# A change to a kernel

A Trainium2 kernel in raw Bass. Each change is traced through the code before it is run; then its result is given, and at the end why.

## The inputs

From the reference program:

~~~python
kernel_name = 'mk_seq_postln_d1_jaxref_r8_41ce86'
_drawn_inputs = setup_inputs
def setup_inputs(seed: int=0):
    np.random.seed(seed)
    _w = jnp.asarray
    def _L0_attn_setup():
        import jax, jax.numpy as jnp
        import numpy as np
        HEADS = 16
        DIM_HEAD = 64
        B, T, C = (4, 256, 128)
        def apply_rope(x):
            d = x.shape[-1]
            seq_len = x.shape[1]
            inv_freq = 1.0 / 10000.0 ** (jnp.arange(0, d, 2, dtype=jnp.float32) / d)
            pos = jnp.arange(seq_len, dtype=jnp.float32)
            ang = pos[:, None] * inv_freq[None, :]
            sin = jnp.sin(ang)[None]
            cos = jnp.cos(ang)[None]
            x1, x2 = (x[..., 0::2], x[..., 1::2])
            rot = jnp.stack([x1 * cos - x2 * sin, x1 * sin + x2 * cos], axis=-1)
            return rot.reshape(x.shape)
        key = jax.random.key(seed)
        ks = jax.random.split(key, 6)
        inner = HEADS * DIM_HEAD
        w = 0.02
        return {'x': jax.random.normal(ks[0], (B, T, C), dtype=jnp.float32), 'Wq': jax.random.normal(ks[1], (C, inner), dtype=jnp.float32) * w, 'Wk': jax.random.normal(ks[2], (C, inner), dtype=jnp.float32) * w, 'Wv': jax.random.normal(ks[3], (C, inner), dtype=jnp.float32) * w, 'Wo': jax.random.normal(ks[4], (inner, C), dtype=jnp.float32) * w, 'bo': jnp.zeros((C,), dtype=jnp.float32)}
    _L0_attn_in = _L0_attn_setup()
    def _L0_ffn_setup():
        import jax, jax.numpy as jnp
        import numpy as np
        B, S, H, E, K, I = (4, 256, 128, 8, 2, 512)
        GATE_EPS = 1e-06
        LN_EPS = 1e-05
        key = jax.random.key(seed)
        k0, k1, k2, k3 = jax.random.split(key, 4)
        x = jax.random.normal(k0, (B, S, H), jnp.float32)
        gate_w = jax.random.normal(k1, (E, H), jnp.float32) * np.float32(np.sqrt(2.0 / (H + E)))
        expert_bias = jnp.zeros((E,), jnp.float32)
        w_up = jax.random.normal(k2, (E, I, H), jnp.float32) * np.float32(np.sqrt(2.0 / (H + I)))
        w_down = jax.random.normal(k3, (E, H, I), jnp.float32) * np.float32(np.sqrt(2.0 / (H + I)))
        return {'x': x, 'gate_w': gate_w, 'expert_bias': expert_bias, 'w_up': w_up, 'w_down': w_down}
    _L0_ffn_in = _L0_ffn_setup()
    _d = {'L0_attn_x': _L0_attn_in['x'], 'L0_attn_Wq': _L0_attn_in['Wq'], 'L0_attn_Wk': _L0_attn_in['Wk'], 'L0_attn_Wv': _L0_attn_in['Wv'], 'L0_attn_Wo': _L0_attn_in['Wo'], 'L0_attn_bo': _L0_attn_in['bo'], 'L0_ffn_gate_w': _L0_ffn_in['gate_w'], 'L0_ffn_expert_bias': _L0_ffn_in['expert_bias'], 'L0_ffn_w_up': _L0_ffn_in['w_up'], 'L0_ffn_w_down': _L0_ffn_in['w_down']}
    _x0 = _d['L0_attn_x']
    _d['L0_attn_x'] = jax.random.normal(jax.random.fold_in(jax.random.key(seed), 1), (8, 512, 128), dtype=_x0.dtype)
    del _x0
    return _d
def setup_inputs(seed=0):
    import zlib
    import numpy as np
    out = dict(_drawn_inputs(seed))
    spreads = {'L0_attn_bo': (0.0, 0.1), 'L0_ffn_expert_bias': (0.0, 0.1)}
    factors = {'L0_attn_Wq': 8.0, 'L0_attn_Wk': 8.0}
    for name, (base, spread) in spreads.items():
        noise = np.random.default_rng([zlib.crc32(name.encode()), seed]).standard_normal(out[name].shape)
        drawn = base * np.exp(spread * noise) if base else spread * noise
        out[name] = jnp.asarray(drawn.astype(out[name].dtype))
    for name, factor in factors.items():
        out[name] = (out[name] * factor).astype(out[name].dtype)
    return out
~~~

## The kernel

This version passes the check below. Parts that the changes do not touch are left out, as marked.

~~~python
import concourse.bass as bass
from concourse import mybir
from contextlib import ExitStack
F32 = mybir.dt.float32
F32R = mybir.dt.float32r
ALU = mybir.AluOpType
ACT = mybir.ActivationFunctionType
AX = mybir.AxisListType
P = 128
B, T, C = 8, 512, 128
D = 64
HEADS = 16
PAIRS = HEADS // 2
E, I = 8, 512
QB = T // P
NT = B * QB
IB = I // P
UNITS = B * PAIRS
BLK = 2 * QB
ORDER = [(0, 3), (1, 3), (0, 2), (1, 2), (0, 0), (1, 0), (0, 1), (1, 1)]
GROUPS = [[3], [2, 0], [1]]
FIRST_OF = [0, 2, 6]
DONE_BY = [2, 6, 8]
VS = 4
VBLOCKS = B * PAIRS // VS * QB
K = 2
TILES = (B * T * K + E * (P - 1)) // P + 1
# ... lines 28 to 34 stand in the diff
EARLY = (KNOWN * T * K - E * (P - 1)) // P
EARLY -= EARLY % GROUP
AB_SEGMENTS, LATE_SEGMENTS = 2 * E, 4 * E
COMPLETE = [EARLY + E] * FRONT + [EARLY + 2 * E] * (KNOWN - FRONT) + [TILES - E, TILES]
BIG = 2.0 ** 20
ROW = C + 2
LN_EPS = 1e-5
# ... lines 42 to 65 stand in the diff
NEWTON = 3
NEG = -3.0e38
HUGE = 3.0e38
def build_block(nc, xT_h, x_h, wqk_h, wv_h, wo_h, bo_h, cos_h, sin_h, gate_h, ebias_h, wup_h, wdown_h, xrows, yrows, out_h):
    ctx = ExitStack()
    with ctx:
        def sb(name, shape, dtype=F32):
            return ctx.enter_context(nc.sbuf_tensor(name, shape, dtype))
        def ps(name, shape=(P, 512)):
            return ctx.enter_context(nc.psum_tensor(name, list(shape), F32))
        def sem(name):
            return ctx.enter_context(nc.semaphore(name))
# ... lines 78 to 81 left out
        bo_t = sb("bo_t", [P, C])
        gate_t = sb("gate_t", [P, E])
        ebias_t = sb("ebias_t", [P, E])
# ... lines 85 to 99 stand in the diff
        wqk = sb("wqk", [P, PAIRS // 2, 2, 4 * P], F32R)
        wv_parts = sb("wv_parts", [P, 2, PAIRS * P], F32R)
        wo = [sb(f"wo{i}", [P, C]) for i in range(2)]
# ... lines 103 to 108 left out
        q_cos, q_rot, k_cos, k_rot = (shared[:, 2 * QB * VS * P + PAIRS * P + i * T:2 * QB * VS * P + PAIRS * P + i * T + T] for i in range(4))
# ... lines 110 to 119 left out
        mv = sb("mv", [P, QB, 2])
        rstd, var_eps, root_t = (sb(n, [P, QB]) for n in ("rstd", "var_eps", "root_t"))
# ... lines 122 to 134 left out
        pay = [sb(f"pay{i}", [P, QB, K, ROW]) for i in range(2)]
# ... lines 136 to 138 left out
        offset = sb("offset", [P, E])
# ... lines 140 to 146 stand in the diff
        table_e = sb("table_e", [2, TILES], I32)
        table_r = sb("table_r", [2, TILES], I32)
        tile_expert, tile_row = table_e[0:1, :], table_r[1:2, :]
        pad_at = sb("pad_at", [1, E], I32)
        wdown = sb("wdown", [P, E * IB, C])
        xt = [sb(f"xt{i}", [P, ROW])[:, :] for i in range(8)]
        xt += [t[:, i * ROW:i * ROW + ROW] for t, n in ((cos_t, 3), (sin_t, 3), (qT[1], 2)) for i in range(n)]
        xT = [sb(f"xT{i}", [P, P]) for i in range(4)]
        w_tile = [sb(f"w_tile{i}", [P, I]) for i in range(2)] + [qT[0], kT[0]]
# ... lines 156 to 163 stand in the diff
        sd2 = sb("sd2", [P, 2, NT])
        rstd2 = sb("rstd2", [P, 2, NT])
        shift2 = sb("shift2", [P, 2, NT])
        SB = [ps(f"SB{i}") for i in range(4)]
        TB = ps("TB", (P, 2, 512))
        AB = ps("AB")
# ... lines 170 to 176 stand in the diff
        wv_high, wv_split = sem("wv_high"), sem("wv_split")
        wqk_in = [sem(f"wqk_in{i}") for i in range(PAIRS // 2)]
# ... lines 179 to 181 left out
        pool_set = sem("pool_set")
# ... lines 183 to 190 left out
        y_read = sem("y_read")
# ... lines 192 to 200 left out
        refined, x1_ready = sem("refined"), sem("x1_ready")
        pay_copied, x1_kept = sem("pay_copied"), sem("x1_kept")
# ... lines 203 to 206 left out
        rows_sent = [sem(f"rows_sent{i}") for i in range(3)]
        pad_set, pads_ready, pads_sent = sem("pad_set"), sem("pads_ready"), sem("pads_sent")
        spare_sent = sem("spare_sent")
        tables_ready = sem("tables_ready")
        steps_set = sem("steps_set")
# ... lines 212 to 218 stand in the diff
        down_done, y_ready = sem("down_done"), sem("y_ready")
        y_turn = sem("y_turn")
        ys_sent = [sem(f"ys_sent{i}") for i in range(XT)]
        y_in = [sem(f"y_in{i}") for i in range(B)]
        y_summed = sem("y_summed")
        summed, spaced = sem("summed"), sem("spaced")
        counted = sem("counted")
        gathered1, gathered2 = sem("gathered1"), sem("gathered2")
# ... lines 227 to 234 stand in the diff
            flat = PT[b // 4][:, :, :, :].rearrange("p h b q -> p (h b q)")
            n = QB * K * C
            return flat[:, (b % 4) * n:(b % 4 + 1) * n].rearrange("p (t c) -> p t c", t=QB)
        block = ctx.enter_context(nc.Block())
        def wait(eng, semaphore, count):
            if not isinstance(count, int) or count > 0:
                eng.wait_ge(semaphore, count)
# ... lines 242 to 246 left out
        def tiles(eng, emit, late=None):
            for t in range(TILES):
                if t == EARLY and late is not None:
                    late()
                emit(t, t % XT, t == 0, t == TILES - 1)
        def values(engine, table, at, n, limit):
            return nc.values_load_multi_w_load_instructions(table[0:1, bass.ds(at, n)], engines=[engine], min_val=0, max_val=limit)[1]
# ... lines 254 to 260 stand in the diff
        def prefix(engine, done, n, dst):
# ... lines 262 to 268 left out
        def _(sp):
            def attention_loads(u, p, n, batch, first, last):
# ... lines 271 to 278 left out
                if n == 0 and not last_batch(batch):
                    wait(sp, x_high, batch)
                    wait(sp, x_split, batch)
                    if batch == 1:
                        sp.wait_ge(v_proj, 3 * QB)
                    sp.dma_start(x_next[:, :], xT_h[:, bass.ds(batch * T + T, T)]).then_inc(x_next_in, 16)
                wait(sp, y_done, u - 1)
                sp.dma_start(wo[p][:, :], wo_h[bass.ds((u % PAIRS) * P, P), :]).then_inc(wo_in[p], 16)
# ... lines 287 to 289 left out
                    load_x(batch + 1)
# ... lines 291 to 299 stand in the diff
                        sp.wait_ge(pv_done, UNITS - VS)
                    if 4 in UP_AT[u]:
                        sp.wait_ge(wv_split, 2)
                    if 6 in UP_AT[u]:
                        sp.wait_ge(q_ready, UNITS)
# ... lines 305 to 310 left out
            def load_x(b):
                rows = x_h.rearrange("(t p) c -> p t c", p=P)
                sp.dma_start(x_acc[:, b * QB:b * QB + QB, :], rows[:, b * QB:b * QB + QB, :]).then_inc(x_in, 16)
            def load_up(e):
                sp.dma_start(wup[:, e * I:e * I + I], wup_h[:, e * I:e * I + I]).then_inc(w_in, 16)
            def copy_rows(b):
                sp.wait_ge(x1_ready, (QB + 1) * (b + 1))
                sp.dma_start(pay[b % 2][:, :, 1, 0:C], pay[b % 2][:, :, 0, 0:C]).then_inc(pay_copied, 16)
                sp.dma_start(x_acc[:, b * QB:b * QB + QB, :], pay[b % 2][:, :, 0, 0:C]).then_inc(x1_kept, 16)
# ... lines 320 to 326 stand in the diff
                    sp.wait_ge(ys_sent[s], 16 * ((COMPLETE[b] - s + XT - 1) // XT))
                y_v = yrows[Y0:Y0 + B * T * K, :].rearrange("(t p k) c -> p t (k c)", p=P, k=K)
                sp.dma_start(y_buf(b), y_v[:, QB * b:QB * b + QB, :]).then_inc(y_in[b], 16)
            def send_pad(e):
# ... lines 331 to 337 stand in the diff
                sp.wait_ge(pads_sent, 16 * E)
                sp.wait_ge(tables_ready, 2)
            def tile_loads(t, s, first, last):
                if t == LAST_COPY:
                    copy_rows(B - 1)
                if t in LAST_PADS:
                    send_pad(LAST_PADS.index(t))
                if t == 8:
                    sp.wait_ge(scored, BLK * UNITS)
# ... lines 347 to 364 stand in the diff
        def _(pool):
            nc.gpsimd.memset(ident[:, :], 0.0).then_inc(pool_set, 1)
# ... lines 367 to 381 stand in the diff
                                    base=0, pattern=[[-1, P]], channel_multiplier=1).then_inc(pool_set, 1)
            nc.gpsimd.affine_select(out=causal[:, T - P:T], in_=causal[:, T - P:T], compare_op=ALU.is_ge, fill=NEG,
                                    base=0, pattern=[[-1, P]], channel_multiplier=1).then_inc(pool_set, 1)
            pool.wait_ge(consts_in, 16 * 5)
            def rotate_q(u, p):
                pool.wait_ge(q_read, u + 1)
                nc.gpsimd.tensor_tensor(q_rot, q_rot, sin_t[:, :], ALU.mult).then_inc(q_mul, 1)
                wait(pool, scored, BLK * (u - 1))
                pool.wait_ge(q_mul, u + 1)
                nc.gpsimd.tensor_tensor(qT[p][:, :], q_cos, q_rot, ALU.add).then_inc(q_ready, 1)
            def rotate_k(u, p):
                pool.wait_ge(k_read, u + 1)
                nc.gpsimd.tensor_tensor(k_rot, k_rot, sin_t[:, :], ALU.mult).then_inc(k_mul, 1)
# ... lines 395 to 397 left out
            def split_weights(i):
# ... lines 399 to 401 left out
                nc.gpsimd.tensor_tensor(wqk[:, i, 1, :], w_stage[i][:, :], wqk[:, i, 0, :], ALU.subtract).then_inc(w_split, 1)
            def split_values(i):
# ... lines 404 to 407 left out
                nc.gpsimd.tensor_tensor(wv_parts[:, 1, half], wv[:, half], wv_parts[:, 0, half], ALU.subtract).then_inc(wv_split, 1)
            def norm_tile(b, i):
                if i == 0:
                    pool.wait_ge(refined, NEWTON * 3 * (b + 1))
                    wait(pool, rows_sent[b % 2], 16 * QB * K * (b // 2))
# ... lines 413 to 419 stand in the diff
                name_rows(b)
            def rows_ready(b):
                pool.wait_ge(routed, ROUTE * b + SLOTS)
                pool.wait_ge(pay_copied, 16 * (b + 1))
            def send_row(b, choice):
                i, k = choice // K, choice % K
                nc.gpsimd.indirect_dma_start(
                    out=xrows, out_offset=bass.IndirectOffsetOnAxis(ap=slot[b % 2][:, k, i:i + 1], axis=0),
                    in_=pay[b % 2][:, i, k, :], in_offset=None).then_inc(sent(b), 16)
            def split_x(batch, u):
                pool.wait_ge(x_high, batch + 1)
                nc.gpsimd.tensor_tensor(x_lo[(batch + 1) % 2][:, :], x_next[:, :], x_hi[(batch + 1) % 2][:, :],
                                        ALU.subtract).then_inc(x_split, 1)
# ... lines 433 to 443 left out
            def done(ins):
                steps[0] += 1
                ins.then_inc(counted, 1)
                pool.wait_ge(counted, steps[0])
# ... lines 448 to 452 left out
            def count_front():
                pool.wait_ge(routed, ROUTE * FRONT)
# ... lines 455 to 461 stand in the diff
                whole(full, -1.0)
                done(nc.gpsimd.tensor_tensor(held[:, :], begun[:, :], full[:, :], ALU.subtract))
# ... lines 464 to 475 left out
            def attention(u, p, n, batch, first, last):
# ... lines 477 to 499 left out
                if 2 <= u < 2 + PAIRS // 2:
                    pool.wait_ge(q_ready, u + 3)
# ... lines 502 to 513 stand in the diff
            rows_ready(B - 2)
            u = UNITS - 1
            for choice, (step, count) in enumerate((
                    (maxed, BLK * u), (maxed, BLK * UNITS), (exped, BLK * UNITS), (pt_ready, 3 * u + 3), (pv_done, UNITS),
# ... lines 518 to 552 stand in the diff
                nc.gpsimd.tensor_tensor(f_acc[:, QB * b:QB * b + QB, :], y[:, :, 0:C], y[:, :, C:K * C],
                                        ALU.add).then_inc(y_summed, 1)
# ... lines 555 to 566 stand in the diff
        def _(pe):
            def project(bank, n, which, batch):
                at = (n % 2) * 2 * P + which * P
# ... lines 570 to 787 left out
            def route_last(t):
                b = B - 1
                if t == LAST_TURN:
                    transpose_x1(b, None)
                if t == LAST_LOGITS:
                    logits(b, None)
                if t == LAST_RANK:
                    pe.wait_ge(routed, ROUTE * b + LOGITS_READ)
                    rank(b, None)
                if t == LAST_TABLE + 6:
                    turn_places(1, route_bank(b))
            def ffn(t, s, first, last):
# ... lines 800 to 806 stand in the diff
# ... lines 807 to 816 left out
        def _(act):
# ... lines 818 to 894 left out
            def ffn(t, s, first, last):
# ... lines 896 to 903 left out
                if t == LAST_PICK + 1:
# ... lines 905 to 937 stand in the diff
            def done(ins):
                steps[0] += 1
                ins.then_inc(chain, 1)
                dve.wait_ge(chain, steps[0])
            swap = [i ^ 1 for i in range(32)]
            def rope_q(u):
                dve.wait_ge(q_proj, u + 1)
                wait(dve, q_ready, u)
# ... lines 946 to 961 left out
            def mask_max(u, j):
                h, qb = ORDER[j]
                group = [qb in members for members in GROUPS].index(True)
                n, at = (qb + 1) * P, 3 * P * GROUPS[group].index(qb)
# ... lines 966 to 970 left out
            def scale_y(u, p):
# ... lines 972 to 978 left out
                for h in range(2):
                    if h == 1:
                        dve.wait_ge(y_read, 2 * u + 1)
                    for i in range(QB):
                        tile = x_tile(u // PAIRS, i)
                        last = nc.vector.scalar_tensor_tensor(
# ... lines 985 to 1117 left out
            def find_places(of, limit, n, col):
                done(nc.vector.tensor_tensor(delta[:, 0:n], base[:, 1:n + 1], base[:, 0:n], ALU.subtract))
                done(nc.vector.tensor_scalar(past[:, 0:n], of[:, 0:n], col[:, :], None, ALU.is_le))
                nc.vector.tensor_tensor_reduce(out=delta[:, 0:n], in0=past[:, 0:n], in1=delta[:, 0:n], scale=1.0, scalar=0.0,
                                               op0=ALU.mult, op1=ALU.add, accum_out=places[:, 1:2])
                done(nc.vector.tensor_tensor_reduce(out=past[:, 0:n], in0=past[:, 0:n], in1=expert_step[:, 0:n], scale=1.0,
                                                    scalar=0.0, op0=ALU.mult, op1=ALU.add, accum_out=places[:, 0:1]))
                nc.vector.tensor_scalar(places[:, 1:2], places[:, 1:2], row_col[:, :], float(limit), ALU.add,
                                        ALU.min).then_inc(places_ready, 1)
# ... lines 1127 to 1156 left out
            def final_table(step):
# ... lines 1158 to 1165 left out
                    done(nc.vector.tensor_scalar(lengths(3), lengths(3), 0.0, None, ALU.max))
# ... lines 1167 to 1176 stand in the diff
                if first:
# ... lines 1178 to 1183 left out
                    dve.wait_ge(pool_set, POOL_SET)
# ... lines 1185 to 1225 left out
            def take_expert(t, e):
                wait(dve, up_done, t - AHEAD + 1)
                nc.vector.tensor_copy(w_tile[t % AHEAD][:, :], wup[:, bass.ds(e * I, I)]).then_inc(w_ready, 1)
            next_experts = []
            def route_last(t):
                b = B - 1
                if t == 0:
                    scale_y(UNITS - 1, 1)
                    normalize(b)
                if t in LAST_BEFORE:
                    count_late(LAST_BEFORE.index(t))
                if t == LAST_SEED:
                    seed_root(b)
                    refine_root(b, 0)
# ... lines 1240 to 1245 stand in the diff
                    read_logits(b)
                    shift_logits(b)
                if t == LAST_PICK + 1:
                    mark_first(b)
# ... lines 1250 to 1256 stand in the diff
                if t == LAST_PLACE:
# ... lines 1258 to 1273 stand in the diff
                    dve.wait_ge(w_in, 16 * 2 * E)
# ... lines 1275 to 1278 left out
                if t + AHEAD < TILES:
                    if t % GROUP == 0:
                        next_experts[:] = experts(t + AHEAD, GROUP)
# ... lines 1282 to 1289 stand in the diff
                dve.wait_ge(gathered1, b + 1)
# ... lines 1291 to 1302 stand in the diff
                last.then_inc(added, 1)
            def stats_half(b):
                dve.wait_ge(added, b + 1)
                for i in range(QB * b, QB * b + QB):
                    last = nc.vector.bn_stats(st2[:, 1, i, :], f_acc[:, i, :])
                last.then_inc(gathered2, 1)
                dve.wait_ge(gathered2, b + 1)
# ... lines 1310 to 1337 stand in the diff
    ang = (np.arange(T, dtype=np.float32)[None, :] * inv_freq[:, None]).astype(np.float32)
# ... lines 1339 to 1342 left out
def kernel(**inputs):
# ... lines 1344 to 1350 left out
    arrays = {
# ... lines 1352 to 1362 left out
        "wdown": a["ffn_w_down"].reshape(E, C, IB, P).transpose(3, 0, 2, 1).reshape(P, E * IB, C),
    }
# ... lines 1365 to 1371 stand in the diff
    r = run_bass_kernel_spmd(nc, [arrays], core_ids=[0])
    return r.results[0]["out_0"].reshape(B, T, C)
~~~

## The check

Each version is built for the chip and then run in the instruction-level simulator with its race detector on. The run must end, and the outputs must be finite and agree with the reference within bounds. A version can fail by a data race, a semaphore race, a deadlock, NaN or inf, wrong values, a read of memory that it has not written, or a refusal by the build. The simulator fills memory that was never written with NaN and refuses most reads of bytes that still belong to an earlier tile. The race detector takes semaphore waits and drains, with what follows from them, as order. Queue order serves between TensorE's matmuls and transposes, except in the row-tile case below; on another engine it does not order a compute instruction's write after an earlier compute instruction's read, whatever the distance. It also counts as data races, when nothing orders them, two engines on one PSUM bank and 32-partition quadrant, reads included; two matmuls from different row tiles of one tiling mode into one bank and quadrant; and two Pool instructions in which different Q7 cores both read or both write the same 16 partitions, the cores being counted from each operand's start partition. A wait on an engine's compute instruction covers its earlier compute instructions. Most reads of SBUF or PSUM bytes last written under another tensor's name are refused, padding included.

## Change 1, to the kernel above

~~~diff
--- before.py
+++ after.py
@@ -28,7 +28,8 @@
 TILES += -TILES % 4
 REGION = B * T + P
 SPARE = E * REGION
-Y0 = TILES * P
+Y0 = 2 * E * P
+SPARES = SPARE + (E - 1) * P
 XT, GROUP = 16, 4
 FRONT = B // 2
 KNOWN = B - 2
@@ -42,24 +43,25 @@
 SEED, LOGITS_READ, SHIFTED, CHOSEN, RANKS_READ, SLOTS, ROUTE = 5, 6, 8, 19, 24, 32, 32
 HIGH_AT, SPLIT_AT = 1, 3
 STATS_AT, NORM_AT, TURN_AT, LOGITS_AT, PICK_AT, CHOOSE_AT, PLACE_AT = 1, 2, 3, 4, 5, 6, 7
-FRONT_AT, FULL_AT, SUMS_AT, EARLY_AT = (FRONT + 1) * PAIRS, UNITS - 6, UNITS - 5, UNITS - 2
+FRONT_AT, FULL_AT, SUMS_AT, EARLY_AT = (FRONT + 1) * PAIRS, UNITS - 4, UNITS - 3, UNITS - 2
 BIAS_AT = 3
 UP_AT = {58: (4,), 59: (5,), 60: (0, 1), 61: (2, 3), 62: (6, 7)}
-POOL_SET = 12
+POOL_SET = 11
 MAGIC = 1.5 * 2.0 ** 23
 STEPS_AT, STEPS_SET = 12, 4 + 2 * 4 + 1
 COUNTED_FRONT, COUNTED = 8, 8 + 9 + 4 + 5
 I32 = mybir.dt.int32
 BF16 = mybir.dt.bfloat16
-LAST_SEED, LAST_NORM, LAST_TURN, LAST_LOGITS, LAST_PICK, LAST_CHOOSE, LAST_RANK, LAST_PLACE, LAST_TABLE = 1, 2, 6, 7, 8, 11, 13, 15, 17
-LAST_COPY, LAST_BEFORE = 24, (3, 5, 6, 10)
-LAST_SENDS = (15, 16, 17, 18, 19, 20, 21, 22)
-LAST_PADS = (32, 33, 34, 35, 36, 37, 38, 39)
-META = 10
-SUM_AT = {0: 56, 1: 58, 2: 60, 3: 62, 4: 66, 5: 68}
-STATS2_AT = {0: 57, 1: 59, 2: 61, 3: 63, 4: 67, 5: 69}
-INSIDE = len(STATS2_AT)
-LATE_STATS_AT, SUM_ROOT_AT = {2: 6, 5: 7}, {3: 6, 6: 7}
+LAST_SEED, LAST_NORM, LAST_TURN, LAST_LOGITS, LAST_PICK, LAST_CHOOSE, LAST_RANK, LAST_PLACE, LAST_TABLE = 1, 3, 5, 6, 7, 10, 11, 14, 15
+LAST_COPY, LAST_BEFORE = 20, (5, 6, 9, 11)
+LAST_SENDS = (14, 15, 16, 17, 18, 19, 20, 21)
+LAST_PADS = (25, 26, 27, 28, 29, 30, 31, 32)
+LOAD_AT = {0: 63, 1: 64, 2: 65, 3: 66, 4: 71, 5: 71}
+SUM_AT = {0: 56, 1: 58, 2: 60, 3: 62}
+STATS2_AT = {0: 57, 1: 59, 2: 61, 3: 63}
+ROOT_AT, ROOT_REST_AT = 64, 65
+ADD_AT = {0: 66, 1: 67, 2: 68, 3: 68}
+HALF_AT = {0: 69, 1: 70, 2: 71, 3: 71}
 AHEAD = GROUP
 GATE_EPS = 1e-6
 ROOT_SEED = float(0x5F3759DF)
@@ -85,15 +87,14 @@
         order = sb("order", [P, E])
         before_t = sb("before_t", [P, P], BF16)
         ones_t = sb("ones_t", [P, P], BF16)
-        row_id = sb("row_id", [P, NT, K])
-        pad_id = sb("pad_id", [P, TILES])
+        row_id = sb("row_id", [P, NT, K], I32)
         tile_col, late_col, row_col = (sb(n, [P, 1]) for n in ("tile_col", "late_col", "row_col"))
         region_late = sb("region_late", [P, E])
         expert_step = sb("expert_step", [P, LATE_SEGMENTS + 1])
         eps_t, eps_sum, eps_half = (sb(n, [P, 1]) for n in ("eps_t", "eps_sum", "eps_half"))
         warm = sb("warm", [P, 1])
         region = sb("region", [P, E])
-        pad_rows = sb("pad_rows", [P, ROW])
+        pad_rows = sb("pad_rows", [P, ROW + 2 * E - 1])
         x_acc = sb("x_acc", [P, NT, C])
         x_next = sb("x_next", [P, T])
         x_hi, x_lo = ([sb(f"{n}{i}", [P, T], F32R) for i in range(2)] for n in ("x_hi", "x_lo"))
@@ -140,7 +141,7 @@
         sums = [sb(f"sums{i}", [P, LATE_SEGMENTS + LATE_SEGMENTS + 1]) for i in range(2)]
         starts = sb("starts", [P, LATE_SEGMENTS + 1])
         starts_ab = sb("starts_ab", [P, AB_SEGMENTS + 1])
-        first_row = sb("first_row", [P, LATE_SEGMENTS])
+        first_row = sb("first_row", [P, LATE_SEGMENTS + 1])
         base = sb("base", [P, LATE_SEGMENTS + 2])
         delta, past = (sb(n, [P, LATE_SEGMENTS + 1]) for n in ("delta", "past"))
         places = sb("places", [P, 2])
@@ -156,8 +157,8 @@
         hT = [sb(f"hT{i}", [P, I]) for i in range(2)] + [x_next]
         w_stage = [w_tile[0], w_tile[1], hT[0], hT[1]]
         ys = [sb(f"ys{i}", [P, C])[:, :] for i in range(4)] + [t[:, i * C:i * C + C] for t in (OT[0], OT[1], kT[1]) for i in range(4)]
-        y_row = sb("y_row", [P, XT], I32)
-        y_weight = sb("y_weight", [P, XT])
+        row_bits = sb("row_bits", [P, FRONT * QB], I32)
+        root_f = sb("root_f", [P, FRONT * QB])
         f_acc = Pr_all[:, :, :].rearrange("p b (n c) -> p (b n) c", c=C)
         st2 = sb("st2", [P, 2, NT, 6])
         mv2 = sb("mv2", [P, 2, NT, 2])
@@ -170,7 +171,7 @@
         OB = ps("OB")
         def v_bank(block):
             return [SB[3][:, :], TB[:, 0, :], TB[:, 1, :], OB[:, :]][block]
-        XB, HB, FB = [AB[:, 0:P], TB[:, 1, 0:P]], [SB[0], SB[1], SB[3]], [OB[:, 0:C], TB[:, 0, 0:C]]
+        XB, HB, FB = [AB[:, 0:P], TB[:, 1, 0:P]], SB[0:3], [OB[:, 0:C], TB[:, 0, 0:C]]
         consts_in = sem("consts_in")
         x_in = sem("x_in")
         x0_in, wv_in, x_next_in = sem("x0_in"), sem("wv_in"), sem("x_next_in")
@@ -212,7 +213,6 @@
         places_ready, places_turned = sem("places_ready"), sem("places_turned")
         w_in = sem("w_in")
         xt_in = [sem(f"xt_in{i}") for i in range(XT)]
-        meta_taken, row_taken = sem("meta_taken"), sem("row_taken")
         x_tr, xT_ready = sem("x_tr"), sem("xT_ready")
         up_done, gelu_done = sem("up_done"), sem("gelu_done")
         w_ready = sem("w_ready")
@@ -227,8 +227,10 @@
         var1, var2, root1, root2 = (sem(n) for n in ("var1", "var2", "root1", "root2"))
         inverted1, inverted2 = sem("inverted1"), sem("inverted2")
         added, factors_ready, normed2 = sem("added"), sem("factors_ready"), sem("normed2")
-        last_normed = sem("last_normed")
+        last_normed, end_normed = sem("last_normed"), sem("end_normed")
         out_sent = sem("out_sent")
+        def pad_row(i):
+            return pad_rows[:, i:i + ROW]
         def x_tile(b, i):
             return x_acc[:, bass.ds(b * QB + i, 1), :].rearrange("p a c -> p (a c)")
         def y_buf(b):
@@ -254,7 +256,7 @@
         def sent(b):
             return rows_sent[2] if b >= KNOWN else rows_sent[b % 2]
         def route_bank(b):
-            return SB[2] if b == B - 1 else AB
+            return SB[3] if b == B - 1 else AB
         ZERO = LATE_SEGMENTS
         def lengths(i):
             return sums[0][:, ZERO + 1 + E * i:ZERO + 1 + E * i + E]
@@ -291,9 +293,8 @@
                 if 1 <= u < 1 + E:
                     e = u - 1
                     sp.dma_start(wdown[:, e * IB:e * IB + IB, :], wdown_h[:, e * IB:e * IB + IB, :]).then_inc(w_in, 16)
-                if u == 1:
-                    sp.wait_ge(pad_set, 1)
-                    sp.dma_start(xrows[SPARE:SPARE + P, :], pad_rows[:, :]).then_inc(spare_sent, 16)
+                    sp.wait_ge(pad_set, 2)
+                    sp.dma_start(xrows[SPARE + e * P:SPARE + e * P + P, :], pad_row(E + e)).then_inc(spare_sent, 16)
                 if u in UP_AT:
                     sp.wait_ge(maxed, BLK * u + DONE_BY[0])
                     if 0 in UP_AT[u]:
@@ -320,7 +321,7 @@
             attention_units(attention_loads)
             for i in range(2):
                 sp.wait_ge(rows_sent[i], 16 * QB * K * KNOWN // 2)
-            sp.wait_ge(spare_sent, 16)
+            sp.wait_ge(spare_sent, 16 * E)
             sp.wait_ge(tables_ready, 1)
             def load_y(b):
                 for s in range(XT):
@@ -331,7 +332,7 @@
                 if e % GROUP == 0:
                     sp.wait_ge(pads_ready, 1)
                     pads[:] = values(mybir.EngineType.SP, pad_at, e, GROUP, SPARE)
-                sp.dma_start(xrows[bass.ds(pads[e % GROUP], P), :], pad_rows[:, :]).then_inc(pads_sent, 16)
+                sp.dma_start(xrows[bass.ds(pads[e % GROUP], P), :], pad_row(e)).then_inc(pads_sent, 16)
             pads = [None] * GROUP
             def last_rows():
                 sp.wait_ge(rows_sent[2], 16 * QB * K * (B - KNOWN))
@@ -347,18 +348,23 @@
                     sp.wait_ge(k_read, UNITS)
                     sp.wait_ge(k_mul, UNITS)
                 if t % GROUP == 0:
-                    rows[:] = values(mybir.EngineType.SP, tile_row, t, GROUP, SPARE)
+                    rows[:] = values(mybir.EngineType.SP, tile_row, t, GROUP, SPARES)
                 wait(sp, x_tr, t - XT + 1)
-                wait(sp, meta_taken, t - XT + 1)
+                wait(sp, ys_sent[s], 16 * (t // XT))
                 sp.dma_start(xt[s], xrows[bass.ds(rows[t % GROUP], P), :]).then_inc(xt_in[s], 16)
+                for b, at in LOAD_AT.items():
+                    if t == at:
+                        load_y(b)
             rows = [None] * GROUP
             tiles(sp, tile_loads, last_rows)
-            for b in range(B):
+            for b in range(KNOWN, B):
                 load_y(b)
             out_v = out_h.rearrange("(t p) c -> p t c", p=P)
             for b in range(B):
                 sp.wait_ge(normed2, b + 1)
                 sp.wait_ge(last_normed, b + 1)
+                if b == B - 1:
+                    sp.wait_ge(end_normed, 1)
                 sp.dma_start(out_v[:, QB * b:QB * b + QB, :], f_acc[:, QB * b:QB * b + QB, :]).then_inc(out_sent, 16)
             sp.wait_ge(out_sent, 16 * B)
         @block.gpsimd
@@ -367,15 +373,17 @@
             nc.gpsimd.memset(causal[:, :], 0.0).then_inc(pool_set, 1)
             nc.gpsimd.iota(order[:, :], pattern=[[-1, E]], base=E, channel_multiplier=0,
                            allow_small_or_imprecise_dtypes=True).then_inc(pool_set, 1)
-            nc.gpsimd.memset(pad_rows[:, :], 0.0).then_inc(pad_set, 1)
+            nc.gpsimd.memset(pad_rows[:, 0:C + 1], 0.0).then_inc(pad_set, 1)
+            nc.gpsimd.iota(pad_rows[:, C + 1:ROW + 2 * E - 1].bitcast(I32), pattern=[[P, 2 * E]], base=0,
+                           channel_multiplier=1).then_inc(pad_set, 1)
             nc.gpsimd.memset(before_t[:, :], 1.0).then_inc(pool_set, 1)
             nc.gpsimd.memset(ones_t[:, :], 1.0).then_inc(pool_set, 1)
             for dst, pattern, first, step in (
-                    (row_id[:, :, :], [[K * P, NT], [1, K]], Y0, K), (pad_id[:, :], [[P, TILES]], 0, 1),
+                    (row_id[:, :, :], [[K * P, NT], [1, K]], Y0, K),
                     (next_row, [[REGION, E]], 0, 0), (region[:, :], [[REGION, E]], 0, 0)):
                 nc.gpsimd.iota(dst, pattern=pattern, base=first, channel_multiplier=step,
                                allow_small_or_imprecise_dtypes=True).then_inc(pool_set, 1)
-            pool.wait_ge(pool_set, 9)
+            pool.wait_ge(pool_set, 8)
             nc.gpsimd.affine_select(out=before_t[:, :], in_=before_t[:, :], compare_op=ALU.is_gt, fill=0.0,
                                     base=0, pattern=[[1, P]], channel_multiplier=-1).then_inc(pool_set, 1)
             nc.gpsimd.affine_select(out=ident[:, :], in_=ident[:, :], compare_op=ALU.not_equal, fill=1.0,
@@ -413,7 +421,7 @@
                 nc.gpsimd.tensor_scalar(pay[b % 2][:, i, 0, 0:C], x_acc[:, b * QB + i, :], mv[:, i, 0:1], rstd[:, i:i + 1],
                                         ALU.subtract, ALU.mult).then_inc(x1_ready, 1)
             def name_rows(b):
-                nc.gpsimd.tensor_copy(pay[b % 2][:, :, :, C + 1], row_id[:, b * QB:b * QB + QB, :]).then_inc(x1_ready, 1)
+                nc.gpsimd.tensor_copy(pay[b % 2][:, :, :, C + 1].bitcast(I32), row_id[:, b * QB:b * QB + QB, :]).then_inc(x1_ready, 1)
             def norm_x1(b):
                 for i in range(QB):
                     norm_tile(b, i)
@@ -455,7 +463,7 @@
                 done(nc.gpsimd.memset(sums[0][:, 0:ZERO + 1], 0.0))
                 done(nc.gpsimd.memset(sums[1][:, 0:ZERO + 1], 0.0))
                 done(nc.gpsimd.memset(base[:, 0:1], 0.0))
-                done(nc.gpsimd.memset(base[:, LATE_SEGMENTS + 1:LATE_SEGMENTS + 2], BIG))
+                done(nc.gpsimd.memset(first_row[:, LATE_SEGMENTS:LATE_SEGMENTS + 1], float(SPARE - EARLY * P)))
                 whole(begun, 1.0)
             def count_full():
                 pool.wait_ge(routed, ROUTE * KNOWN)
@@ -502,12 +510,6 @@
                     split_weights(u - 2)
                 if 2 + PAIRS // 2 <= u < 4 + PAIRS // 2:
                     split_values(u - 2 - PAIRS // 2)
-            def take_meta(t):
-                s = t % XT
-                wait(pool, ys_sent[s], 16 * (t // XT))
-                pool.wait_ge(xt_in[s], 16 * (t // XT + 1))
-                nc.gpsimd.tensor_scalar(y_row[:, s:s + 1], xt[s][:, C + 1:C + 2], pad_id[:, t:t + 1], None, ALU.max).then_inc(row_taken, 1)
-                nc.gpsimd.tensor_copy(y_weight[:, s:s + 1], xt[s][:, C:C + 1]).then_inc(meta_taken, 1)
             rotate_q(0, 0)
             rotate_q(1, 1)
             attention_units(attention)
@@ -518,35 +520,23 @@
                     (y_done, UNITS), (y_read, 2 * UNITS), (xT_ready, 2))):
                 pool.wait_ge(step, count)
                 send_row(B - 2, choice)
-                if choice == QB * K - 2:
-                    take_meta(0)
-                    take_meta(1)
-            for t in range(2, META):
-                take_meta(t)
             def send_y(t, s, first, last):
                 pool.wait_ge(y_ready, t + 1)
-                pool.wait_ge(row_taken, t + 1)
                 pool.sem_inc(y_turn, 1)
                 nc.gpsimd.indirect_dma_start(
-                    out=yrows, out_offset=bass.IndirectOffsetOnAxis(ap=y_row[:, s:s + 1], axis=0),
+                    out=yrows, out_offset=bass.IndirectOffsetOnAxis(ap=xt[s][:, C + 1:C + 2].bitcast(I32), axis=0),
                     in_=ys[s], in_offset=None).then_inc(ys_sent[s], 16)
-                if t + META < TILES:
-                    take_meta(t + META)
-                route_last(t)
-            def route_last(t):
-                b = B - 1
-                if t in (LAST_NORM, LAST_NORM + 1):
-                    i = 2 * (t - LAST_NORM)
-                    norm_tile(b, i)
-                    norm_tile(b, i + 1)
-                if t == LAST_NORM + 1:
-                    name_rows(b)
+                space()
                 if t in LAST_SENDS:
                     if t == LAST_SENDS[0]:
-                        rows_ready(b)
-                    send_row(b, LAST_SENDS.index(t))
-                    nc.gpsimd.memset(k_rot[:, 0:2 * C], 0.0).then_inc(spaced, 1)
-                    pool.wait_ge(spaced, LAST_SENDS.index(t) + 1)
+                        rows_ready(B - 1)
+                    send_row(B - 1, LAST_SENDS.index(t))
+                    space()
+            spaces = [0]
+            def space():
+                wait(pool, spaced, spaces[0])
+                nc.gpsimd.memset(k_rot[:, 0:2 * C], 0.0).then_inc(spaced, 1)
+                spaces[0] += 1
             def sum_choices(b):
                 y = y_buf(b)
                 pool.wait_ge(y_in[b], 16)
@@ -555,12 +545,12 @@
             tiles(pool, send_y)
             def norm_last(b):
                 i = QB * b + QB - 1
-                pool.wait_ge(factors_ready, b + 1)
+                pool.wait_ge(factors_ready, max(b - FRONT + 2, 1))
                 nc.gpsimd.tensor_scalar(f_acc[:, i, :], f_acc[:, i, :], mv2[:, 1, i, 0:1], rstd2[:, 1, i:i + 1],
                                         ALU.subtract, ALU.mult).then_inc(last_normed, 1)
-            sum_choices(B - 2)
+            sum_choices(KNOWN)
             for b in range(B):
-                if b == 2:
+                if b == FRONT:
                     sum_choices(B - 1)
                 norm_last(b)
         @block.tensor
@@ -800,7 +790,7 @@
                 e = None if first else expert(t - 1)
                 if t + 1 < TILES:
                     if t + 1 == 2:
-                        pe.wait_ge(y_read, 2 * UNITS)
+                        pe.wait_ge(y_read, 2 * UNITS - 1)
                     up(t + 1)
                 if t + 3 < TILES:
                     transpose_x(t + 3)
@@ -905,33 +895,39 @@
                     exp_logits(B - 1)
                     nc.scalar.activation(warm[:, :], eps_t[:, :], ACT.Gelu)
             def weight_y(t):
-                act.wait_ge(meta_taken, t + 1)
                 act.wait_ge(down_done, t + 1)
-                nc.scalar.activation(ys[t % XT], FB[t % 2], ACT.Copy, scale=y_weight[:, t % XT:t % XT + 1]).then_inc(y_ready, 1)
+                nc.scalar.activation(ys[t % XT], FB[t % 2], ACT.Copy, scale=xt[t % XT][:, C:C + 1]).then_inc(y_ready, 1)
             tiles(act, ffn)
             weight_y(TILES - 1)
             def root_sum(first, end):
                 of = slice(QB * first, QB * end)
                 act.wait_ge(var1, end)
                 nc.scalar.activation(sd2[:, 0, of], mv2[:, 0, of, 1], ACT.Sqrt, bias=eps_sum[:, 0:1], scale=4.0).then_inc(root1, 1)
-            def root_half(b):
-                of = slice(QB * b, QB * b + QB)
-                act.wait_ge(var2, b + 1)
+            def root_half(first, end):
+                of = slice(QB * first, QB * end)
+                act.wait_ge(var2, end)
                 nc.scalar.activation(sd2[:, 1, of], mv2[:, 1, of, 1], ACT.Sqrt, bias=eps_half[:, 0:1]).then_inc(root2, 1)
-            def norm2_of(b):
-                act.wait_ge(factors_ready, b + 1)
-                for i in range(QB * b, QB * b + QB - 1):
+            def norm2_of(b, n):
+                act.wait_ge(factors_ready, max(b - FRONT + 2, 1))
+                for i in range(QB * b, QB * b + n):
                     last = nc.scalar.activation(f_acc[:, i, :], f_acc[:, i, :], ACT.Identity,
                                                 bias=shift2[:, 1, i:i + 1], scale=rstd2[:, 1, i:i + 1])
                 last.then_inc(normed2, 1)
-            root_sum(0, INSIDE)
-            for k in range(B + 1):
-                if k in SUM_ROOT_AT:
-                    root_sum(SUM_ROOT_AT[k], SUM_ROOT_AT[k] + 1)
-                if k >= 1:
-                    norm2_of(k - 1)
-                if k < B:
-                    root_half(k)
+            root_half(0, FRONT)
+            norm2_of(0, QB - 1)
+            root_sum(FRONT, KNOWN)
+            for b in range(1, FRONT):
+                norm2_of(b, QB - 1)
+            for b in range(FRONT, KNOWN):
+                root_half(b, b + 1)
+            root_sum(KNOWN, KNOWN + 1)
+            for b in range(FRONT, KNOWN):
+                norm2_of(b, QB - 1)
+            root_sum(B - 1, B)
+            root_half(KNOWN, KNOWN + 1)
+            norm2_of(KNOWN, QB - 1)
+            root_half(B - 1, B)
+            norm2_of(B - 1, QB - 2)
         @block.vector
         def _(dve):
             steps = [0]
@@ -1167,10 +1163,10 @@
                 if step == 2:
                     prefix(nc.vector, done, LATE_SEGMENTS, starts)
                 if step == 3:
-                    done(nc.vector.scalar_tensor_tensor(out=base[:, 1:LATE_SEGMENTS + 1], in0=starts[:, 0:LATE_SEGMENTS],
+                    done(nc.vector.scalar_tensor_tensor(out=base[:, 1:LATE_SEGMENTS + 2], in0=starts[:, :],
                                                         scalar=float(-P), in1=first_row[:, :], op0=ALU.mult, op1=ALU.add))
                 if step == 4:
-                    find_places(starts, SPARE, LATE_SEGMENTS + 1, late_col)
+                    find_places(starts, SPARES, LATE_SEGMENTS + 1, late_col)
                 if step == 8:
                     write_tables(1, route_bank(B - 1), slice(EARLY, TILES))
             def attention(u, p, n, batch, first, last):
@@ -1240,6 +1236,8 @@
                 if t == LAST_SEED + 1:
                     refine_root(b, 1)
                     refine_root(b, 2)
+                if t == LAST_NORM:
+                    norm_rows(b)
                 if t == LAST_TURN + 1:
                     copy_x1T(b)
                 if t == LAST_PICK:
@@ -1250,7 +1248,7 @@
                 if t == LAST_CHOOSE:
                     drop_first(b)
                     mark_second(b)
-                if t == LAST_CHOOSE + 2:
+                if t == LAST_CHOOSE + 1:
                     choose(b)
                 if t == LAST_PLACE - 1:
                     read_ranks(b)
@@ -1258,16 +1256,45 @@
                     place_rows(b)
                 if LAST_TABLE <= t < LAST_TABLE + 9:
                     final_table(t - LAST_TABLE)
-                for b, at in SUM_AT.items():
-                    if t == at:
-                        dve.wait_ge(y_in[b], 16)
-                        y = y_buf(b)
-                        nc.vector.tensor_tensor(f_acc[:, QB * b:QB * b + QB, :], y[:, :, 0:C], y[:, :, C:K * C],
-                                                ALU.add).then_inc(summed, 1)
-                for b, at in STATS2_AT.items():
-                    if t == at:
-                        dve.wait_ge(summed, b + 1)
+                for b in range(FRONT):
+                    if t == SUM_AT[b]:
+                        sum_two(b)
+                    if t == STATS2_AT[b]:
                         stats_sum(b)
+                if t == ROOT_AT:
+                    seed_front()
+                if t == ROOT_REST_AT:
+                    refine_front(2)
+                for b in range(FRONT):
+                    if t == ADD_AT[b]:
+                        add_x1(b)
+                    if t == HALF_AT[b]:
+                        stats_half(b)
+            def norm_rows(b):
+                dve.wait_ge(refined, NEWTON * 3 * (b + 1))
+                dve.wait_ge(rows_sent[b % 2], 16 * QB * K * (b // 2))
+                for i in range(QB):
+                    nc.vector.tensor_scalar(pay[b % 2][:, i, 0, 0:C], x_acc[:, b * QB + i, :], mv[:, i, 0:1], rstd[:, i:i + 1],
+                                            ALU.subtract, ALU.mult).then_inc(x1_ready, 1)
+                nc.vector.tensor_copy(pay[b % 2][:, :, :, C + 1].bitcast(I32), row_id[:, b * QB:b * QB + QB, :]).then_inc(x1_ready, 1)
+            def sum_two(b):
+                dve.wait_ge(y_in[b], 16)
+                y = y_buf(b)
+                nc.vector.tensor_tensor(f_acc[:, QB * b:QB * b + QB, :], y[:, :, 0:C], y[:, :, C:K * C], ALU.add).then_inc(summed, 1)
+            front = slice(0, FRONT * QB)
+            def seed_front():
+                dve.wait_ge(var1, FRONT)
+                done(nc.vector.tensor_scalar(sd2[:, 0, front], mv2[:, 0, front, 1], 4.0, 4 * LN_EPS, ALU.mult, ALU.add))
+                done(nc.vector.tensor_scalar(row_bits[:, :], sd2[:, 0, front].bitcast(I32), 1, None, ALU.arith_shift_right))
+                done(nc.vector.tensor_scalar(rstd2[:, 0, front].bitcast(I32), row_bits[:, :], -1.0, ROOT_SEED, ALU.mult, ALU.add))
+                refine_front(1)
+            def refine_front(n):
+                for i in range(n):
+                    root = rstd2[:, 0, front]
+                    done(nc.vector.tensor_tensor(root_f[:, :], root, root, ALU.mult))
+                    done(nc.vector.scalar_tensor_tensor(out=root_f[:, :], in0=root_f[:, :], scalar=-0.5, in1=sd2[:, 0, front],
+                                                        op0=ALU.mult, op1=ALU.mult))
+                    done(nc.vector.scalar_tensor_tensor(out=root, in0=root_f[:, :], scalar=1.5, in1=root, op0=ALU.add, op1=ALU.mult))
             def ffn(t, s, first, last):
                 if first:
                     dve.wait_ge(tables_ready, 1)
@@ -1282,8 +1309,10 @@
                     take_expert(t + AHEAD, next_experts[t % GROUP])
                 route_last(t)
             def stats_sum(b):
-                if b >= INSIDE:
-                    dve.wait_ge(y_summed, b - INSIDE + 1)
+                if b >= KNOWN:
+                    dve.wait_ge(y_summed, b - KNOWN + 1)
+                else:
+                    dve.wait_ge(summed, b + 1)
                 for i in range(QB * b, QB * b + QB):
                     last = nc.vector.bn_stats(st2[:, 0, i, :], f_acc[:, i, :])
                 last.then_inc(gathered1, 1)
@@ -1291,12 +1320,9 @@
                 for i in range(QB * b, QB * b + QB):
                     last = nc.vector.bn_aggr(mv2[:, 0, i, :], st2[:, 0, i, :])
                 last.then_inc(var1, 1)
-            tiles(dve, ffn)
-            def invert_sum(n, first, end):
-                of = slice(QB * first, QB * end)
-                dve.wait_ge(root1, n)
-                nc.vector.reciprocal(rstd2[:, 0, of], sd2[:, 0, of]).then_inc(inverted1, 1)
             def add_x1(b):
+                if b == 0:
+                    dve.wait_ge(x1_kept, 16 * B)
                 for i in range(QB * b, QB * b + QB):
                     last = nc.vector.scalar_tensor_tensor(out=f_acc[:, i, :], in0=f_acc[:, i, :], scalar=rstd2[:, 0, i:i + 1],
                                                           in1=x_acc[:, i, :], op0=ALU.mult, op1=ALU.add)
@@ -1310,28 +1336,44 @@
                 for i in range(QB * b, QB * b + QB):
                     last = nc.vector.bn_aggr(mv2[:, 1, i, :], st2[:, 1, i, :])
                 last.then_inc(var2, 1)
-            def factors(b):
-                of = slice(QB * b, QB * b + QB)
-                dve.wait_ge(root2, b + 1)
+            tiles(dve, ffn)
+            def invert_sum(n, first, end):
+                of = slice(QB * first, QB * end)
+                dve.wait_ge(root1, n)
+                nc.vector.reciprocal(rstd2[:, 0, of], sd2[:, 0, of]).then_inc(inverted1, 1)
+                dve.wait_ge(inverted1, n)
+            def factors(n, first, end):
+                of = slice(QB * first, QB * end)
+                dve.wait_ge(root2, n)
                 nc.vector.reciprocal(rstd2[:, 1, of], sd2[:, 1, of]).then_inc(inverted2, 1)
-                dve.wait_ge(inverted2, b + 1)
+                dve.wait_ge(inverted2, n)
                 nc.vector.scalar_tensor_tensor(out=shift2[:, 1, of], in0=mv2[:, 1, of, 0], scalar=-1.0,
                                                in1=rstd2[:, 1, of], op0=ALU.mult, op1=ALU.mult).then_inc(factors_ready, 1)
-            dve.wait_ge(x1_kept, 16 * B)
-            invert_sum(1, 0, INSIDE)
-            dve.wait_ge(inverted1, 1)
-            for k in range(B + 1):
-                if k in LATE_STATS_AT:
-                    stats_sum(LATE_STATS_AT[k])
-                if INSIDE <= k < B:
-                    invert_sum(k - INSIDE + 2, k, k + 1)
-                    dve.wait_ge(inverted1, k - INSIDE + 2)
-                if k < B:
-                    add_x1(k)
-                if k >= 1:
-                    factors(k - 1)
-                if k < B:
-                    stats_half(k)
+            for b in range(FRONT, KNOWN):
+                sum_two(b)
+                stats_sum(b)
+                if b == FRONT:
+                    factors(1, 0, FRONT)
+            invert_sum(1, FRONT, KNOWN)
+            for b in range(FRONT, KNOWN):
+                add_x1(b)
+                stats_half(b)
+            stats_sum(KNOWN)
+            factors(2, FRONT, FRONT + 1)
+            factors(3, FRONT + 1, KNOWN)
+            invert_sum(2, KNOWN, KNOWN + 1)
+            add_x1(KNOWN)
+            stats_sum(B - 1)
+            stats_half(KNOWN)
+            invert_sum(3, B - 1, B)
+            add_x1(B - 1)
+            factors(4, KNOWN, KNOWN + 1)
+            stats_half(B - 1)
+            factors(5, B - 1, B)
+            i = NT - 2
+            dve.wait_ge(factors_ready, 5)
+            nc.vector.tensor_scalar(f_acc[:, i, :], f_acc[:, i, :], mv2[:, 1, i, 0:1], rstd2[:, 1, i:i + 1], ALU.subtract,
+                                    ALU.mult).then_inc(end_normed, 1)
 def rope_tables():
     import numpy as np
     inv_freq = (np.float32(1.0) / np.float32(10000.0) ** (np.arange(0, D, 2, dtype=np.float32) / np.float32(D))).astype(np.float32)
@@ -1365,7 +1407,7 @@
     arrays = {f"in_{k}": np.ascontiguousarray(v) for k, v in arrays.items()}
     nc = bacc.Bacc("TRN2", target_bir_lowering=False, num_devices=1)
     args = [nc.dram_tensor(k, v.shape, mybir.dt.from_np(v.dtype), kind="ExternalInput").ap() for k, v in arrays.items()]
-    args.append(nc.dram_tensor("xrows", (SPARE + P, ROW), F32, kind="Internal").ap())
+    args.append(nc.dram_tensor("xrows", (SPARES + P, ROW), F32, kind="Internal").ap())
     args.append(nc.dram_tensor("yrows", (Y0 + B * T * K, C), F32, kind="Internal").ap())
     out = nc.dram_tensor("out_0", (B * T, C), F32, kind="ExternalOutput").ap()
     build_block(nc, *args, out)
~~~

### Trace

1. Hunks in order.
- `Y0` becomes 2048; `SPARES` = `SPARE` + 7·128; schedule constants move; `POOL_SET` becomes 11.
- `row_id` becomes I32; `pad_id`, `y_row`, `y_weight` go; `pad_rows` has 145 columns, `first_row` 33; `row_bits`, `root_f` are new.
- `HB` = `SB[0:3]`; `route_bank(7)` = `SB[3]`; `meta_taken`, `row_taken` go; `end_normed`, `pad_row` are new.
- SP: 8 spare blocks, `ys_sent` wait before each `xt` load, `load_y` inside the loop.
- Pool: iota into `pad_rows`, `first_row` memset, `take_meta` removed, offsets read from `xt`, `space()`, new tail counts.
- PE: `y_read` 127. ACT: scale from `xt`, new tail.
- DVE: table over 33 entries, `norm_rows`, Newton root, new tail. `xrows` grows.

2. Constants: `TILES` = 9208//128 + 1 = 72, `EARLY` = 5128//128 = 40, `COMPLETE` = 48,48,48,48,56,56,64,72.

3. `pool_set`: ident, causal, order, before_t, ones_t and three iotas give 8; three selects give 11. Both waits agree. `pad_set` reaches 2, `spare_sent` 128.

4. `pad_row(i)` spans columns i to i+129, at most 144. The memset writes 0–128, the iota 129–144, so every byte is written under `pad_rows`. Column `C+1` of window i holds i·128+p. The weight column holds 0 for i = 0, otherwise integer bits below 2048, a finite subnormal. Pads name `yrows` rows 0–1023, spares 1024–2047, all below `Y0`; indices within one scatter are distinct.

5. Can two tiles scatter to the same spare rows? The deltas telescope to `base[33]` = `SPARE` − 40·128 − 128·`starts[32]`. With `row_col` rising 128 per tile, successive spare tiles take successive blocks. 8192 rows need at least 64 tiles, so at most 8 are spare: blocks 0–7, the last at `SPARES`, inside `xrows`. The setting of `row_col` and the other uses of `first_row` are left out. `base[33]` is written in step 3 of `final_table`, under `done`, before step 4 reads it; `count_front` keeps its number of `done` calls.

6. Waits lost with `take_meta`: `ys_sent[s]`, `xt_in[s]`, `row_taken`, `meta_taken`.
- ACT reads `xt[s]` after `down_done` t+1, which follows PE's work on tile t, which needs the loaded tile; PE's `xt_in` wait is left out.
- The scatter reads its offsets after `y_ready` t+1.
- Does the load of tile 16 overwrite `xt[0]` under those readers? `wait(sp, ys_sent[s], 16 * (t // XT))` asks 16 at t = 16 and 64 at t = 71 (s = 7, tile 55). The Trainium skill, "DMA: Bandwidth & Descriptors", states that the full 16 means all data landed; that follows ACT's read through `y_ready`.
- ACT's rewrite of `ys[s]` follows the same wait through the load and `down_done`.

7. Can the earlier schedule lock? DVE trip t needs `up_done` t+1; SP trip t needs tile t−16 sent.
- Pool at t = 14 waits `pay_copied` 128. SP issues it at t = 20, after the load of tile 19 (tile 3 sent) and `x1_ready` 40 (DVE t = 3). Both lie behind Pool's position.
- Pool's `routed` wait is met at DVE t = 14, needing `up(14)` only.
- SP at t = 25 waits `pads_ready`, having loaded tiles to 24. Even DVE t = 23 needs only `up(23)`, issued at PE t = 22 before `transpose_x(25)`.
- DVE t = 56 waits `y_in[0]`: SP t = 63 needs tile 47 sent, whose weights DVE copied at t = 43. For b = 3, DVE t = 62 against SP t = 66 needs tile 50. At SP t = 71 `load_y(4)` needs tile 55.
No cycle forms in these.

8. `norm_rows(7)` on DVE. `refined` 72 covers DVE's earlier writes of `x_acc`, `mv`, `rstd`. `rows_sent[1]` 384 is batches 1, 3, 5. `row_id` is behind `pool_set`; ids stay below 2^24, so the I32 copy is exact. It adds five increments, 35 to 40. Can they mix with Pool's for batch 6? DVE routes batch 6 from a transpose of Pool's normalized rows and only later reaches tile 3; SP's tile loads follow `copy_rows(6)`'s place in the attention loop, which is left out. The read of `pay[1]` by batch 5's `x1_kept` DMA has no printed wait on `x1_kept` itself ahead of this write in either version; whether another printed wait covers it turns on left-out lines.

9. Banks. `up(2)` now writes `SB[2]` after `y_read` 127, the end of head 0 of the last `scale_y`. That orders it if head 0 reads `SB[2]`; the bank names in `scale_y` are left out. `SB[3]` is next written by `transpose_x1(7)` at t = 5, from rows DVE writes at t = 3, after `refined` 72 has covered all of `scale_y`.

10. `space()`: each memset of `k_rot` waits for the one before (`spaced` 0, 1, … 79). The first follows Pool's waits on `pv_done` 64 and `y_ready` 1, downstream of the last key rotation.

11. Front root. `seed_front` at t = 64 waits `var1` 4, raised at t = 63. It forms 4·var + 4·eps, the argument of `root_sum` if `eps_sum` is 4·eps. The update is root·(1.5 − 0.5·a·root²), three rounds, each instruction under `done`. `row_bits` and `root_f` are written before they are read. `add_x1` runs at 66, 67, 68, 68 after `x1_kept` 128; `stats_half` at 69, 70, 71, 71 waits `added` 1–4. Its overwrite of `f_acc` follows `gathered1`. Both functions are defined above the moved `tiles(dve, ffn)`.

12. Tail counts. `root1`: 1 for batches 4–5, 2 for 6, 3 for 7, matching `invert_sum`. `root2`: 1 for 0–3, then 2, 3, 4, 5, matching `factors` and `max(b - FRONT + 2, 1)`. Interleaving: `factors(1)` needs `var2` 4, present at t = 71; `root_sum(4, 6)` needs `var1` 6; `factors(2)`, `factors(3)` follow `stats_half` 4 and 5; `stats_sum(6)` needs Pool's first sum; `stats_sum(7)` needs the sum after `norm_last(3)`, which needs `factors_ready` 1; ACT reaches `root_sum(7, 8)` with `factors_ready` 3 already given. Each wait finds its producer earlier. Batch 7 is normalized as tiles 28–29 on ACT, 30 on DVE, 31 on Pool, and SP waits `normed2`, `last_normed`, `end_normed`.

13. Space and operands: `pad_id` frees 288 bytes, the new tiles add under 200. The scale pointer and the offsets are 4-byte SBUF columns at 4-byte offsets.

14. Weighing. The printed lines show no certain fault. Two points rest on omitted lines: the bank behind `y_read` 127 and the `x1_kept` read of `pay[1]`; either would be a data race. The riskiest printed access is the reload of `xt[s]` under ACT's scale read and the scatter's offset read, closed by `wait(sp, ys_sent[s], 16 * (t // XT))`. The version is expected to pass, with a data race as the likeliest alternative.

Verdict before the run: it passes the check (chance of passing: 62 in 100).

### Result

The version passed the check. It also gave the right result on a Trainium2 chip.

## Why change 1 passed

A near version failed with a data race:

~~~text
RaceCondition: Single-core race (core 0)
WRITE(yrows) without proper synchronization with prior op WRITE(yrows) that updates ys_sent12 to 64, but this WRITE only waited on ys_sent12 >= 48. Both are SDMA packets (numbered per (queue, engine) ring, over the whole run, in the order their producers registered them): prior is packet #124 on SWDGE queue 0 (qPoolDynamic) engine 7; current is packet #125 on SWDGE queue 0 (qPoolDynamic) engine 0: different SDMA engines of one queue, and nothing but a waited semaphore orders packets across engines. Remedy: wait the earlier DMA's semaphore before issuing the later one, or keep every packet of o [cut]
[cut]
~~~

From that version to this one (the hunks that bear on the fault; 4 others are left out):

~~~diff
--- before.py
+++ after.py
@@ -29,5 +29,6 @@
 REGION = B * T + P
 SPARE = E * REGION
-Y0 = TILES * P
+Y0 = 2 * E * P
+SPARES = SPARE + (E - 1) * P
 XT, GROUP = 16, 4
 FRONT = B // 2
@@ -291,7 +294,6 @@
                     e = u - 1
                     sp.dma_start(wdown[:, e * IB:e * IB + IB, :], wdown_h[:, e * IB:e * IB + IB, :]).then_inc(w_in, 16)
-                if u == 1:
                     sp.wait_ge(pad_set, 2)
-                    sp.dma_start(xrows[SPARE:SPARE + P, :], pad_rows[:, :]).then_inc(spare_sent, 16)
+                    sp.dma_start(xrows[SPARE + e * P:SPARE + e * P + P, :], pad_row(E + e)).then_inc(spare_sent, 16)
                 if u in UP_AT:
                     sp.wait_ge(maxed, BLK * u + DONE_BY[0])
@@ -320,5 +322,5 @@
             for i in range(2):
                 sp.wait_ge(rows_sent[i], 16 * QB * K * KNOWN // 2)
-            sp.wait_ge(spare_sent, 16)
+            sp.wait_ge(spare_sent, 16 * E)
             sp.wait_ge(tables_ready, 1)
             def load_y(b):
@@ -347,5 +349,5 @@
                     sp.wait_ge(k_mul, UNITS)
                 if t % GROUP == 0:
-                    rows[:] = values(mybir.EngineType.SP, tile_row, t, GROUP, SPARE)
+                    rows[:] = values(mybir.EngineType.SP, tile_row, t, GROUP, SPARES)
                 wait(sp, x_tr, t - XT + 1)
                 wait(sp, ys_sent[s], 16 * (t // XT))
@@ -373,5 +375,6 @@
                            allow_small_or_imprecise_dtypes=True).then_inc(pool_set, 1)
             nc.gpsimd.memset(pad_rows[:, 0:C + 1], 0.0).then_inc(pad_set, 1)
-            nc.gpsimd.iota(pad_rows[:, C + 1:C + 2].bitcast(I32), pattern=[[0, 1]], base=0, channel_multiplier=1).then_inc(pad_set, 1)
+            nc.gpsimd.iota(pad_rows[:, C + 1:ROW + 2 * E - 1].bitcast(I32), pattern=[[P, 2 * E]], base=0,
+                           channel_multiplier=1).then_inc(pad_set, 1)
             nc.gpsimd.memset(before_t[:, :], 1.0).then_inc(pool_set, 1)
             nc.gpsimd.memset(ones_t[:, :], 1.0).then_inc(pool_set, 1)
@@ -461,5 +464,5 @@
                 done(nc.gpsimd.memset(sums[1][:, 0:ZERO + 1], 0.0))
                 done(nc.gpsimd.memset(base[:, 0:1], 0.0))
-                done(nc.gpsimd.memset(base[:, LATE_SEGMENTS + 1:LATE_SEGMENTS + 2], BIG))
+                done(nc.gpsimd.memset(first_row[:, LATE_SEGMENTS:LATE_SEGMENTS + 1], float(SPARE - EARLY * P)))
                 whole(begun, 1.0)
             def count_full():
@@ -1161,8 +1164,8 @@
                     prefix(nc.vector, done, LATE_SEGMENTS, starts)
                 if step == 3:
-                    done(nc.vector.scalar_tensor_tensor(out=base[:, 1:LATE_SEGMENTS + 1], in0=starts[:, 0:LATE_SEGMENTS],
+                    done(nc.vector.scalar_tensor_tensor(out=base[:, 1:LATE_SEGMENTS + 2], in0=starts[:, :],
                                                         scalar=float(-P), in1=first_row[:, :], op0=ALU.mult, op1=ALU.add))
                 if step == 4:
-                    find_places(starts, SPARE, LATE_SEGMENTS + 1, late_col)
+                    find_places(starts, SPARES, LATE_SEGMENTS + 1, late_col)
                 if step == 8:
                     write_tables(1, route_bank(B - 1), slice(EARLY, TILES))
@@ -1405,5 +1408,5 @@
     nc = bacc.Bacc("TRN2", target_bir_lowering=False, num_devices=1)
     args = [nc.dram_tensor(k, v.shape, mybir.dt.from_np(v.dtype), kind="ExternalInput").ap() for k, v in arrays.items()]
-    args.append(nc.dram_tensor("xrows", (SPARE + P, ROW), F32, kind="Internal").ap())
+    args.append(nc.dram_tensor("xrows", (SPARES + P, ROW), F32, kind="Internal").ap())
     args.append(nc.dram_tensor("yrows", (Y0 + B * T * K, C), F32, kind="Internal").ap())
     out = nc.dram_tensor("out_0", (B * T, C), F32, kind="ExternalOutput").ap()
~~~

The exposed place is the scatter into `yrows`. The change drops `take_meta`, whose max with `pad_id` gave each tile its own dump rows, so the pad rows must now carry distinct ids.

The rule comes from the message: only a waited semaphore orders packets across SDMA engines. The Trainium skill, "DMA: Bandwidth & Descriptors", agrees.

In the near version the iota had `pattern=[[0, 1]]`, so every pad and spare row named `yrows` rows 0 to 127. `ys_sent12` going from 48 to 64 is tile 60. The later scatter waited only for 48 and is likely a following tile with pad rows.

Here `pattern=[[P, 2 * E]]` and `pad_row(i)` give id i·128+p. The pad of expert e names block e and spare block e names block 8+e, all below `Y0` = 2048. `first_row[:, LATE_SEGMENTS:LATE_SEGMENTS + 1]` with the limit `SPARES` moves successive spare tiles to successive blocks, given that `row_col` (set in left-out lines) rises 128 per tile; at most 72 − 64 = 8 blocks are needed.

`load_y` reads only from `Y0` upward, so the near version's overlap likely touched only discarded rows (no chip run of that version is shown).

The trace in hindsight. The forecast was right. Steps 4 and 5 decided it: distinct ids per window and one block per spare tile remove the overlap on which the near version failed. Step 14 ranked the reload of `xt[s]` as the riskiest access, whereas the near version broke at the `yrows` scatter. Step 4 did not state that no row of an expert's pad block feeds two tiles.

Steps 5 (`row_col`), 6 (PE's `xt_in` wait), 7 (`up`, `pads_ready`), 8 (`x1_kept` read of `pay[1]`), 9 (banks of `scale_y`) and 11 (`eps_sum`) rested on left-out lines. The pass settles the doubts of steps 8 and 9 for the race detector; the correct result bears out step 11.

To carry over. When a change alters where an indirect scatter takes its offsets, list the destination rows of pad and spare entries as well as real ones. Check that scatters which can be in flight together name disjoint rows, or that the later one waits for the earlier one's full semaphore count.
